# A change to a kernel

A Trainium2 kernel in raw Bass. Each change is traced through the code before it is run; then its result is given, and at the end why.

## The inputs

From the reference program:

~~~python
kernel_name = 'mk_gnn_ffn_d1_gnn_r8_44c12b'
~~~

The reference program's inputs, by name, type and shape:

~~~text
x: float32 [6250, 256]
src: int32 [106250]
dst: int32 [106250]
edge_type_400: int32 [106250]
L0_gnn_rel1: float32 [400, 256]
L0_gnn_W_in1: float32 [256, 256]
L0_gnn_W_out1: float32 [256, 256]
L0_gnn_W_loop1: float32 [256, 256]
L0_gnn_b1: float32 [256]
L0_gnn_rel2: float32 [400, 256]
L0_gnn_W_in2: float32 [256, 256]
L0_gnn_W_out2: float32 [256, 256]
L0_gnn_W_loop2: float32 [256, 256]
L0_gnn_b2: float32 [256]
L0_gnn_res: float32 [1]
L0_gnn_mu_w: float32 [256, 256]
L0_gnn_mu_b: float32 [256]
L0_ffn_Wr: float32 [256, 8]
L0_ffn_br: float32 [8]
L0_ffn_W1: float32 [8, 256, 512]
L0_ffn_b1: float32 [8, 512]
L0_ffn_W2: float32 [8, 512, 256]
L0_ffn_b2: float32 [8, 256]
L0_ffn_gamma: float32 [256]
L0_ffn_beta: float32 [256]
~~~

## The kernel

This version passes the check below. Parts that the changes do not touch are left out, as marked.

~~~python
from contextlib import ExitStack
import concourse.bass as bass
from concourse import mybir
ALU = mybir.AluOpType
ACT = mybir.ActivationFunctionType
F32 = mybir.dt.float32
I32 = mybir.dt.int32
U32 = mybir.dt.uint32
F32R = mybir.dt.float32r
AX_X = mybir.AxisListType.X
ds = bass.ds
P = 128
NODES, DIM = 6250, 256
# ... lines 14 to 20 left out
GROUP = 4
RING = 16
GROUPS_IN_RING = RING // GROUP
TILES_HALF = -(-HALF // (P * RING)) * RING
TILES = 2 * TILES_HALF
GROUPS = TILES // GROUP
STEPS = TILES // RING
WIN = 80
PAIRS = GROUPS // 2
assert PAIRS % 2 == 0 and GROUPS_IN_RING == 4
HOT_ACT = 2
CLEAR_AT = 32
WINDOWS = -(-NODES // WIN)
ACC_W = NODES_PAD
assert NODES - 1 + WIN <= ACC_W
FAR = 16384
RELS = 400
TYPE_ROWS = GROUPS // 2
assert TYPE_ROWS <= P
# ... lines 40 to 46 stand in the diff
TOP = 2
EPS = 1e-5
DEEP = 4
BUFS = 4
CAPACITY = float(-(-NODES * 5 // (4 * EXPERTS)))
def wait_past(eng, sem, value):
    if not isinstance(value, int) or value > 0:
        eng.wait_ge(sem, value)
def wait_apart(eng, sem, value, passed):
    if not isinstance(value, int) or value > 0:
        eng.wait_ge(sem, value)
        eng.sem_inc(passed, 1)
def over_chunks(eng, *stages, ring=2, deep=None):
    unroll = deep or ring
    def turn(c, step, q):
        for lag, stage in stages:
            if not isinstance(c, int) or 0 <= c - lag < CHUNKS:
# ... lines 64 to 88 left out
    def sem(self, name):
        self.sems.append(self.nc.alloc_semaphore(f"{self.name}_{name}"))
        return self.sems[-1]
# ... lines 92 to 103 left out
def phase_setup(nc, K, x, dst_tiles, src_tiles, res, emb, types):
    with ExitStack() as ctx:
        s = Scope(nc, ctx, "set")
        dst_i = s.sb("dst_i", [P, TILES], I32)
        types_i = s.sb("types_i", [P, 2 * GROUP * P], I32)
# ... lines 109 to 131 left out
        consts = s.sem("consts")
        zeroed = s.sem("zeroed")
        tables = s.sem("tables")
        chain = s.sem("chain")
# ... lines 136 to 153 left out
        passed = s.sem("passed")
        block = ctx.enter_context(nc.Block())
        @block.sync
        def _(sp):
            def load(c, b, n, d, m):
                wait_past(sp, emb_late, c + 1 - 2 * BUFS)
                sp.dma_start(x_rows[:, d], rows_of(x, c)).then_inc(x_in[d], 16)
            def store(c, b, n, d, m):
                sp.wait_ge(emb_late, c + 1)
                sp.dma_start(rows_of(emb, c), e_rows[:, b]).then_inc(stored[b], 16)
            over_chunks(sp, (0, load), (6, store), ring=BUFS, deep=2 * BUFS)
            sp.wait_ge(res_in, 16)
            sp.wait_ge(src_in, 16)
            for b in range(BUFS):
                sp.wait_ge(stored[b], 16 * -(-(CHUNKS - b) // BUFS))
        @block.gpsimd
        def _(pool):
            pool.memset(K["ident"][:], 0.0).then_inc(consts, 1)
            pool.memset(K["ones_r"][:].bitcast(F32), 1.0).then_inc(consts, 1)
            pool.iota(K["type_of"][:], [[P, RCHUNKS]], base=0, channel_multiplier=1,
                      allow_small_or_imprecise_dtypes=True).then_inc(consts, 1)
            pool.memset(K["minus_half"][:], -0.5).then_inc(consts, 1)
            pool.memset(K["eps"][:], EPS).then_inc(consts, 1)
            pool.memset(K["zeros"][:], 0.0).then_inc(consts, 1)
            pool.iota(K["node_iota"][:], [[1, WIN]], base=0, channel_multiplier=0,
                      allow_small_or_imprecise_dtypes=True).then_inc(consts, 1)
            pool.iota(half_at[:], [[ACC_W, 2], [0, PAIRS // 2]], base=0, channel_multiplier=0,
                      allow_small_or_imprecise_dtypes=True).then_inc(consts, 1)
            pool.wait_ge(consts, 8)
            pool.affine_select(out=K["ident"][:], in_=K["ident"][:], compare_op=ALU.not_equal, fill=1.0,
                               base=0, pattern=[[-1, P]], channel_multiplier=1).then_inc(consts, 1)
            def inverse_deviation(c, b, n):
                pool.wait_ge(mv_done, 2 * c + 2)
                wait_past(pool, emb_late, c + 1 - BUFS)
                pool.tensor_tensor(rstd[:, b], mv[:, b, :, 1], K["eps"][:], ALU.add).then_inc(rstd_done, 1)
                pool.tensor_tensor(minus_mean[:, b], mv[:, b, 1, 0:1], minus_one[:], ALU.mult).then_inc(turned_round, 1)
                pool.wait_ge(rstd_done, 2 * c + 1)
                pool.tensor_tensor(rstd[:, b], rstd[:, b], K["minus_half"][:, 0:2], ALU.pow).then_inc(rstd_done, 1)
                pool.wait_ge(rstd_done, 2 * c + 2)
                pool.wait_ge(turned_round, c + 1)
                pool.tensor_tensor(minus_mean[:, b], minus_mean[:, b], rstd[:, b, 1:2], ALU.mult).then_inc(centred, 1)
            def clear_degrees(c, b, n):
                pool.tensor_copy(K["deg"][:, ds(c * CHUNK, CHUNK)],
                                 K["zeros"][:].rearrange("p n k -> p (n k)")[:, 0:CHUNK]).then_inc(deg_zeroed, 1)
            pool.memset(minus_one[:], -1.0).then_inc(sign_made, 1)
            pool.wait_ge(sign_made, 1)
            over_chunks(pool, (0, inverse_deviation), (0, clear_degrees), ring=BUFS)
        @block.vector
        def _(dve):
            def lowest_and_highest(c, *place):
                if isinstance(c, int) and c == 1:
                    dve.wait_ge(tables, 1)
                    dve.scalar_tensor_tensor(real[:], K["dst"][:], float(FAR), K["dst"][:],
                                             ALU.is_lt, ALU.mult).then_inc(chain, 1)
                    dve.tensor_reduce(reach[:, 0], K["dst"][:].rearrange("p (g t) -> p g t", t=2 * GROUP), AX_X,
                                      ALU.min).then_inc(reached, 1)
                    dve.wait_ge(chain, 1)
                    dve.tensor_reduce(reach[:, 1], real[:].rearrange("p (g t) -> p g t", t=2 * GROUP), AX_X,
                                      ALU.max).then_inc(reached, 1)
            def of_all_rows(c, *place):
                if isinstance(c, int) and c == 5:
# ... lines 215 to 217 left out
                    for h, sign in enumerate((-1.0, 1.0)):
                        dve.wait_ge(ends_done, h + 1)
                        dve.tensor_scalar(spread[0:PAIRS, h], K["ident"][0:PAIRS, 0:PAIRS], ends[0:PAIRS, h:h + 1], sign,
                                          ALU.mult, ALU.mult).then_inc(spread_done, 1)
            def edge_tables(c, *place):
                if not isinstance(c, int) or c != 3:
                    return
                dve.wait_ge(widened, 1)
                dve.tensor_copy(span[:], gmax).then_inc(chain, 1)
                dve.tensor_tensor(K["dst_rel"][:].rearrange("p (g t) -> p g t", t=2 * GROUP),
                                  K["dst"][:].rearrange("p (g t) -> p g t", t=2 * GROUP),
                                  minus_gmin.unsqueeze(2).to_broadcast([P, PAIRS, 2 * GROUP]), ALU.add).then_inc(chain, 1)
                dve.tensor_tensor(acc_at[:], half_at[:], minus_gmin, ALU.subtract).then_inc(chain, 1)
                dve.tensor_copy(K["half_at"][:], half_at[:]).then_inc(chain, 1)
                dve.wait_ge(chain, 2)
                dve.tensor_tensor(span[:], span[:], minus_gmin, ALU.add).then_inc(chain, 1)
                dve.wait_ge(chain, 4)
                dve.tensor_copy(K["acc_at"][:], acc_at[:]).then_inc(chain, 1)
                dve.wait_ge(chain, 6)
# ... lines 237 to 245 stand in the diff
                dve.wait_ge(x_in[d], 16 * (m + 1))
                for j in range(2):
                    dve.bn_stats(stats[:, b, j], x_rows[:, d, j]).then_inc(stats_done, 1)
                wait_past(dve, emb_late, c + 1 - BUFS)
                for j in range(2):
                    wait_apart(dve, stats_done, 2 * c + 1 + j, passed)
                    dve.bn_aggr(mv[:, b, j], stats[:, b, j]).then_inc(mv_done, 1)
            def normalize(c, b, n, d, m):
                dve.wait_ge(rstd_done, 2 * c + 2)
                wait_past(dve, stored[b], 16 * n)
                wait_past(dve, tr_done, c + 1 - BUFS)
                dve.tensor_scalar(e_rows[:, b, 0], x_rows[:, d, 0], mv[:, b, 0, 0:1],
                                  rstd[:, b, 0:1], ALU.subtract, ALU.mult).then_inc(emb_done, 1)
            dve.wait_ge(consts, 9)
            over_chunks(dve, (0, moments), (1, normalize), (0, lowest_and_highest), (0, of_all_rows), (6, edge_tables),
                        ring=BUFS, deep=2 * BUFS)
        @block.tensor
        def _(pe):
            pe.wait_ge(consts, 9)
            def transpose(c, b, n):
                pe.wait_ge(emb_late, c + 1)
                wait_past(pe, copied, c + 1 - BUFS)
                for k in range(DC):
                    for j in range(2):
                        ins = pe.transpose(tr[b][:, k, j * P:(j + 1) * P],
                                           e_rows[:, b, j, k * P:(k + 1) * P], K["ident"][:])
                ins.then_inc(tr_done, 1)
            def turn_reach(c, *place):
                if isinstance(c, int) and c == 2:
                    pe.wait_ge(reached, 2)
                    for h in range(2):
                        ins = pe.transpose(turned[0:PAIRS, h], reach[:, h], K["ident"][:])
                    ins.then_inc(reach_turned, 1)
            def widen_ends(c, *place):
                if isinstance(c, int) and c == 2:
                    pe.wait_ge(spread_done, 2)
                    for h in range(2):
                        ins = pe.matmul(wide[:, h], K["ones_r"][0:PAIRS].bitcast(F32), spread[0:PAIRS, h], start=True,
                                        stop=True)
                    ins.then_inc(widened, 1)
            over_chunks(pe, (5, widen_ends), (0, transpose), (0, turn_reach), ring=BUFS)
        @block.scalar
        def _(act):
            act.dma_start(dst_i[:], dst_tiles).then_inc(dst_in, 16)
            act.dma_start(types_i[0:TYPE_ROWS], types.rearrange("(p k) -> p k", p=TYPE_ROWS)).then_inc(types_in, 16)
            act.dma_start(K["res"][:], res.partition_broadcast(P)).then_inc(res_in, 16)
            act.dma_start(K["src"][:], src_tiles).then_inc(src_in, 16)
            act.wait_ge(dst_in, 16)
            act.copy(K["dst"][:], dst_i[:]).then_inc(tables, 1)
            act.wait_ge(types_in, 16)
            act.copy(K["typ"][0:TYPE_ROWS], types_i[0:TYPE_ROWS]).then_inc(tables, 1)
            act.wait_ge(consts, 9)
            def normalize(c, b, n, d, m):
                act.wait_ge(centred, c + 1)
                act.wait_ge(emb_done, c + 1)
                act.activation(e_rows[:, b, 1], x_rows[:, d, 1], ACT.Identity, bias=minus_mean[:, b],
                               scale=rstd[:, b, 1:2]).then_inc(emb_late, 1)
            def copy(c, b, n, d, m):
                act.wait_ge(tr_done, c + 1)
                act.copy(columns(K, ds(c, 1)).rearrange("p o k n -> p (o k) n"), tr[b][:]).then_inc(copied, 1)
            def clear(c, b, n, d, m):
                act.copy(K["acc"][:, ds(c * CHUNK, CHUNK), :], K["zeros"][:]).then_inc(zeroed, 1)
            over_chunks(act, (1, normalize), (0, clear), (3, copy), ring=BUFS, deep=2 * BUFS)
def over_groups(eng, *stages, rolled=False):
    def turn(i, q):
        for lag, stage in stages:
            step = i + (q - lag) // GROUPS_IN_RING
            g = GROUPS_IN_RING * i + q - lag
            if not isinstance(g, int) or 0 <= g < GROUPS:
                stage(g, (q - lag) % GROUPS_IN_RING, step)
    apart = 2 if rolled else STEPS
# ... lines 317 to 325 left out
def phase_edges(nc, K, layer, nodes, rel, nodes_t, matrices):
    first = layer == 0
    with ExitStack() as ctx:
        s = Scope(nc, ctx, f"edge{layer}")
        rel_hi = s.sb("rel_hi", [P, RCHUNKS, DIM], F32R)
        rel_lo = s.sb("rel_lo", [P, FULL, DIM], F32R)
        pick = s.sb("pick", [P, P], F32R)
        hot = s.sb("hot", [P, 2, RCHUNKS, GROUP * P], F32R)
        w_raw = K["work"][:].rearrange("p a b f -> p (a b f)")
        xg = [w_raw.rearrange("p (t d) -> p t d", d=DIM), s.sb("xg", [P, RING // 2, DIM])[:]]
        rel_sb = xg[1][:, RING // 2 - RCHUNKS:, :]
        m_hi = s.sb("m_hi", [P, 2, GROUP, DIM + 2], F32R)
        m_lo = s.sb("m_lo", [P, 2, GROUP, DIM], F32R)
        sel = s.sb("sel", [P, GROUPS_IN_RING, GROUP * WIN + P - WIN], F32R)
        sums_sb = s.sb("sums_sb", [WIN, 2, DIM + 2])
        shifted = s.sb("shifted", [P, GROUP])
        win_base = s.sb("win_base", [P, 1])
        rg = [s.ps(f"rg{b}", [P, GROUP, DIM]) for b in range(2)]
        typ = [s.ps(f"typ{b}", [P, GROUP * P]) for b in range(2)]
        small = [s.ps(f"small{b}", [P, 512]) for b in range(2)]
        sums = [v[:, 0:DIM + 2] for v in small]
# ... lines 347 to 353 stand in the diff
        typ_done = s.sem("typ_done")
        gathered = [s.sem(f"gathered{q}") for q in range(GROUPS_IN_RING)]
        hot_done = s.sem("hot_done")
        distances = s.sem("distances")
        hot_act = s.sem("hot_act")
        rel_done = s.sem("rel_done")
        rel_tile = s.sem("rel_tile")
        messages = s.sem("messages")
        hi_done = s.sem("hi_done")
        lo_done = s.sem("lo_done")
        filled = s.sem("filled")
        summed = s.sem("summed")
        sums_copied = s.sem("sums_copied")
        turned = s.sem("turned")
        added = s.sem("added")
        win_step = s.sem("win_step")
        win_selected = s.sem("win_selected")
        win_summed = s.sem("win_summed")
        win_added = s.sem("win_added")
        passed = s.sem("passed")
        matrices_in = s.sem("matrices_in")
        if first:
            columns_out = s.sem("columns_out")
            cleared = s.sem("cleared")
        block = ctx.enter_context(nc.Block())
        @block.sync
# ... lines 380 to 390 stand in the diff
                                 columns(K, chunks).rearrange("p c k n -> p c (k n)")).then_inc(columns_out, 16)
            sp.wait_ge(messages, GROUPS - 2)
            for k, matrix in enumerate(matrices):
                sp.dma_start(w_raw[:, k * DC * DIM:(k + 1) * DC * DIM].rearrange("p (c m) -> p c m", c=DC),
                             matrix.rearrange("(c p) m -> p c m", p=P)).then_inc(matrices_in, 16)
            sp.wait_ge(matrices_in, 16 * len(matrices))
            if first:
                sp.wait_ge(columns_out, 16 * CHUNKS // 5)
        @block.gpsimd
        def _(pool):
            def gather(g, q, i):
                if isinstance(g, int) and g == GROUPS_IN_RING - 1:
                    pool.wait_ge(rel_split, 3)
                for t in range(GROUP):
                    if t < GROUP - 1:
                        wait_past(pool, rel_tile, (GROUP - 1) * (g - 2) + t + 1)
                    else:
                        wait_past(pool, rel_done, g - 1)
                    at = K["src"][:, GROUP * g + t:GROUP * g + t + 1]
                    pool.indirect_dma_start(xg[q // 2][:, GROUP * (q % 2) + t, :], None, nodes,
# ... lines 411 to 413 left out
        def _(act):
            def high(g, q, i):
                act.wait_ge(messages, g + 1)
                act.copy(m_hi[:, q % 2, :, 0:DIM], rg[q % 2][:]).then_inc(hi_done, 1)
            def distance(g, q, i):
                act.wait_ge(typ_done, g + 1)
                for c in range(HOT_ACT):
                    act.activation(hot[:, q % 2, c], typ[q % 2][:], ACT.Abs,
                                   bias=K["minus_type"][:, c:c + 1]).then_inc(distances, 1)
            def one_hot(g, q, i):
                for c in range(HOT_ACT):
                    act.wait_ge(distances, HOT_ACT * g + c + 1)
                    ins = act.activation(hot[:, q % 2, c], hot[:, q % 2, c].bitcast(F32), ACT.Relu,
# ... lines 427 to 437 left out
                if first and CLEAR_AT <= g < CLEAR_AT + CHUNKS:
                    clear(g - CLEAR_AT)
            def later(stage):
                def run(g, q, i):
                    if not isinstance(g, int) or g > 0:
                        stage(g, q, i)
                return run
            distance(0, 0, 0)
            one_hot(0, 0, 0)
            widest = act.value_load(K["span"][0:1, 0:1], min_val=0, max_val=2 * FAR)
            with act.If(widest >= WIN):
                if first:
                    for c in range(CHUNKS):
                        clear(c)
                over_groups(act, (0, later(distance)), (2, high), (0, later(one_hot)), rolled=True)
            with act.Else():
# ... lines 454 to 460 stand in the diff
                for c in range(HOT_ACT, RCHUNKS):
                    ins = dve.tensor_scalar(hot[:, q % 2, c], typ[q % 2][:], K["type_of"][:, c:c + 1], None,
                                            ALU.is_equal)
                ins.then_inc(hot_done, 1)
            def one_hot_later(g, q, i):
                if not isinstance(g, int) or g > 0:
                    one_hot(g, q, i)
            def message(g, q, i):
                at = slice(GROUP * (q % 2), GROUP * (q % 2 + 1))
                dve.wait_ge(gathered[q], 16 * GROUP * (i + 1))
                dve.wait_ge(rel_done, g + 1)
                dve.tensor_tensor(rg[q % 2][:], xg[q // 2][:, at, :], rg[q % 2][:], ALU.mult).then_inc(messages, 1)
            def low(g, q, i):
                dve.wait_ge(hi_done, g + 1)
                dve.tensor_tensor(m_lo[:, q % 2], rg[q % 2][:], m_hi[:, q % 2, :, 0:DIM].bitcast(F32),
                                  ALU.subtract).then_inc(lo_done, 1)
            def select(out, dst):
                return dve.tensor_tensor(out, K["node_iota"][:].unsqueeze(1).to_broadcast([P, GROUP, WIN]),
                                         dst.unsqueeze(2).to_broadcast([P, GROUP, WIN]), ALU.is_equal)
            def add(b, base, acc_at):
                part = K["acc"][:, ds(acc_at, WIN), :]
                ins = dve.tensor_tensor(part, part, sums_t[b][:, 0:DC, :].rearrange("p k n -> p n k"), ALU.add)
                if first:
                    part = K["deg"][:, ds(base, WIN)]
                    ins = dve.tensor_tensor(part, part, sums_t[b][:, DC, :], ALU.add)
                return ins
            def short():
                def one_window(g, q, i):
                    select(sel_at(q, 0, GROUP * WIN).rearrange("p (t n) -> p t n", n=WIN),
                           K["dst_rel"][:, ds(GROUP * g, GROUP)])
                def add_window(g, q, i):
# ... lines 492 to 500 left out
                    add(q // 2, acc_at - half_at, acc_at).then_inc(added, 1)
                over_groups(dve, (2, message), (2, one_window), (4, add_window), (2, low), (0, one_hot_later))
            def long():
# ... lines 504 to 510 left out
                        dve.tensor_copy(pick[0:TYPE_ROWS], K["ident"][0:TYPE_ROWS, ds(2 * i + q // 2, 1)]
                                        .to_broadcast([TYPE_ROWS, P])).then_inc(picked, 1)
                def all_windows(g, q, i):
                    half_at = dve.value_load(K["half_at"][0:1, ds(2 * i + q // 2, 1)], min_val=0, max_val=ACC_W)
                    dve.memset(win_base[:], -float(WIN)).then_inc(win_step, 1)
                    with dve.Fori(0, WINDOWS) as w:
                        dve.wait_ge(win_step, g * (2 * WINDOWS + 1) + 2 * w + 1)
                        dve.tensor_scalar(win_base[:], win_base[:], float(WIN), None, ALU.add).then_inc(win_step, 1)
                        dve.wait_ge(win_step, g * (2 * WINDOWS + 1) + 2 * w + 2)
                        dve.tensor_scalar(shifted[:], K["dst"][:, ds(GROUP * g, GROUP)], win_base[:, 0:1], None,
                                          ALU.subtract).then_inc(win_step, 1)
                        dve.wait_ge(win_step, g * (2 * WINDOWS + 1) + 2 * w + 3)
                        select(sel_at(q, 0, GROUP * WIN).rearrange("p (t n) -> p t n", n=WIN),
                               shifted[:]).then_inc(win_selected, 1)
                        dve.wait_ge(win_summed, g * WINDOWS + w + 1)
                        add(0, w * WIN, half_at + w * WIN).then_inc(win_added, 1)
                over_groups(dve, (0, pick_row), (2, message), (2, low), (0, one_hot_later), (3, all_windows),
# ... lines 528 to 540 stand in the diff
            widest = dve.value_load(K["span"][0:1, 0:1], min_val=0, max_val=2 * FAR)
            with dve.If(widest >= WIN):
                long()
            with dve.Else():
                short()
        @block.tensor
        def _(pe):
            def spread_types(g, q, i):
                if isinstance(g, int):
                    row = K["ident_r"][0:TYPE_ROWS, g // 2:g // 2 + 1].to_broadcast([TYPE_ROWS, P])
                else:
                    pe.wait_ge(picked, 2 * i + q // 2 + 1)
                    row = pick[0:TYPE_ROWS, :]
                pe.matmul(typ[q % 2][:], row, K["typ"][0:TYPE_ROWS, q % 2 * GROUP * P:(q % 2 + 1) * GROUP * P],
                          start=True, stop=True).then_inc(typ_done, 1)
            def spread_later(g, q, i):
                if not isinstance(g, int) or g > 1:
                    spread_types(g, q, i)
            def relation_rows(g, q, i):
                if isinstance(g, int) and g == 0:
                    pe.wait_ge(rel_split, 3)
# ... lines 562 to 573 stand in the diff
                def one_window(g, q, i):
                    pe.wait_ge(lo_done, g + 1)
                    for t in range(GROUP):
                        lhs = sel_at(q, t, P)
                        pe.matmul(sums[q // 2][:], lhs, m_hi[:, q % 2, t, :], start=(q % 2 == 0 and t == 0), stop=False)
                        ins = pe.matmul(sums[q // 2][:, 0:DIM], lhs, m_lo[:, q % 2, t, :], start=False,
                                        stop=(q % 2 == 1 and t == GROUP - 1))
                    if q % 2 == 1:
                        ins.then_inc(summed, 1)
                def turn_over(g, q, i):
                    if q % 2 == 0:
                        return
                    pe.wait_ge(sums_copied, g // 2 + 1)
                    for k in range(DC):
                        ins = pe.transpose(sums_t[q // 2][:, k, :], sums_sb[:, q // 2, k * P:(k + 1) * P],
                                           K["ident"][0:WIN, 0:WIN])
                    if first:
                        ins = pe.transpose(sums_t[q // 2][:, DC, :],
# ... lines 592 to 595 left out
            def long():
                def sum_window(q):
                    for k in range(DC):
                        for part in (m_hi, m_lo):
                            for t in range(GROUP):
                                ins = pe.matmul(sums_t[0][:, k, :], part[:, q % 2, t, k * P:(k + 1) * P],
                                                sel_at(q, t, WIN), start=(part is m_hi and t == 0),
                                                stop=(part is m_lo and t == GROUP - 1))
                    if first:
                        for t in range(GROUP):
                            ins = pe.matmul(sums_t[0][:, DC, :], K["ones_r"][:], sel_at(q, t, WIN),
                                            start=(t == 0), stop=(t == GROUP - 1))
# ... lines 608 to 624 left out
def phase_dense(nc, K, layer, prev_t, next_t, next_rows, b, tail=None):
    first = layer == 0
    with ExitStack() as ctx:
# ... lines 628 to 632 left out
        rows = work[:, 1].rearrange("p b (j d) -> p b j d", j=2)
# ... lines 634 to 645 left out
        halves = [slice(k * n_mat * DC * DIM // 2, (k + 1) * n_mat * DC * DIM // 2) for k in range(2)]
# ... lines 647 to 701 left out
        def part(k, c):
            return K["ln_parts"][:, k, ds(c, 1)].rearrange("p o k n -> p (o k) n")
        block = ctx.enter_context(nc.Block())
        def low_part(eng, h, c, b):
            eng.wait_ge(scaled_hi, 2 * c + h + 1)
            wait_past(eng, lin_done, c - 1)
            eng.tensor_tensor(scaled[1][:, b, h], sums(h, c).rearrange("p n k -> p k n"),
                              scaled[0][:, b, h].bitcast(F32), ALU.subtract).then_inc(scaled_lo[h], 1)
        @block.sync
        def _(sp):
# ... lines 712 to 726 left out
            def store_rows(c, b, n, d, m):
                sp.wait_ge(rows_done, c + 1)
                sp.dma_start(rows_of(next_rows, c), rows[:, b]).then_inc(rows_out[b], 16)
            def store_x2(c, b, n, d, m):
# ... lines 731 to 733 left out
                sp.dma_start(rows_of(xl_dram, c, parts(c)), rows[:, b, 0:parts(c)]).then_inc(rows_out[b], 16)
# ... lines 735 to 749 left out
        def _(pool):
            def previous_low(c, b, n, d, m):
                pool.wait_ge(prev_hi, c + 1)
                wait_past(pool, lin_done, c - 1)
                pool.tensor_tensor(prev_parts[1][:, b], prev[:, d], prev_parts[0][:, b].bitcast(F32),
                                   ALU.subtract).then_inc(prev_lo, 1)
# ... lines 756 to 762 left out
            def inverse_deviation(c, b, n, d, m):
                pool.wait_ge(mv_done, 2 * c + parts(c))
                wait_past(pool, rows_done, c - 1)
                at = slice(0, parts(c))
                pool.tensor_tensor(rstd[:, b, at], mv[:, b, at, 1], K["eps"][:, at], ALU.add).then_inc(rstd_done, 1)
                pool.tensor_tensor(minus_mean[:, b, at], mv[:, b, at, 0], minus_one[:, at], ALU.mult)\
# ... lines 769 to 773 left out
                pool.tensor_tensor(minus_mean[:, b, at], minus_mean[:, b, at], rstd[:, b, at], ALU.mult)\
                    .then_inc(centred, 1)
            def add_bias(c, b, n, d, m):
# ... lines 777 to 779 left out
                pool.tensor_tensor(xb[:, d], xb[:, d], mub_sb[:].unsqueeze(1).to_broadcast([P, 2, DIM]),
                                   ALU.add).then_inc(xb_done, 1)
            def h_low(c, b, n, d, m):
                pool.wait_ge(h_hi, c + 1)
                wait_past(pool, mu_done, c - 1)
                at = slice(0, width(c))
                pool.tensor_tensor(h_parts[1][:, b, :, at], h_t[:, b, :, at], h_parts[0][:, b, :, at].bitcast(F32),
                                   ALU.subtract).then_inc(h_lo, 1)
            over_chunks(pool, (0, previous_low), (4, inverse_deviation), (2, h_low), (2, add_bias), deep=DEEP)
        @block.vector
        def _(dve):
            def clamp(a, z):
                at = slice(a * CHUNK, z * CHUNK)
# ... lines 793 to 795 left out
            def scale(c, b, n, d, m):
# ... lines 797 to 801 left out
                for h in range(2):
                    dve.tensor_tensor(sums(h, c), sums(h, c), degrees(c).unsqueeze(2).to_broadcast([P, CHUNK, DC]),
                                      ALU.mult).then_inc(scaled_done, 1)
# ... lines 805 to 810 left out
            def combine(c, b, n, d, m):
                dve.wait_ge(lin_done, c + 1)
                wait_past(dve, h_lo, c - 1)
                at = slice(0, width(c))
                dve.tensor_tensor(h_t[:, b, :, at], lin[b][:, :, at],
                                  degrees(c)[:, at].unsqueeze(1).to_broadcast([P, DC, width(c)]),
                                  ALU.mult).then_inc(normed, 1)
                dve.wait_ge(normed, c + 1)
                dve.tensor_tensor(h_t[:, b, :, at], h_t[:, b, :, at], own[b][:, :, at], ALU.add).then_inc(combined, 1)
            def residual(c, b, n, d, m):
                dve.wait_ge(tanh_done, DC * c + DC)
                at = slice(0, width(c))
                dve.scalar_tensor_tensor(h_t[:, b, :, at], h_t[:, b, :, at], K["res"][:, 0:1], prev[:, d, :, at],
                                         ALU.mult, ALU.add).then_inc(h_done, 1)
            def moments(c, b, n, d, m):
                dve.wait_ge(mu_done, c + 1)
                dve.wait_ge(xb_done, c + 1)
                at = slice(0, parts(c))
                dve.tensor_tensor(x2[:, d, at], xb[:, d, at], mu[b][:, at], ALU.add).then_inc(x2_done, 1)
# ... lines 830 to 836 left out
            def columns_low(c, b, n, d, m):
                dve.wait_ge(cols_hi, c + 1)
                at = slice(0, width(c))
                dve.tensor_tensor(part(1, c)[:, :, at], tr[b][:, :, at], part(0, c)[:, :, at].bitcast(F32),
                                  ALU.subtract).then_inc(cols_lo, 1)
            def weights_low(c, *place):
                if isinstance(c, int) and c == 0:
                    for k, half in enumerate(halves):
                        dve.wait_ge(w_hi, k + 1)
                        dve.tensor_tensor(w[1][:].rearrange("p a c m -> p (a c m)")[:, half], w_raw[:, half],
                                          w[0][:].rearrange("p a c m -> p (a c m)")[:, half].bitcast(F32),
                                          ALU.subtract).then_inc(w_lo, 1)
# ... lines 849 to 854 left out
        def _(pe):
            pe.wait_ge(w_lo, 2)
            def linear(c, b, n, d, m):
# ... lines 858 to 864 left out
                at = slice(0, width(c))
                for o in range(DC):
                    cols = slice(o * P, (o + 1) * P)
# ... lines 868 to 892 left out
            def to_columns(c, b, n, d, m):
                pe.wait_ge(rows_done, c + 1)
                wait_past(pe, cols_lo, c - 1)
                for k in range(DC):
                    for j in range(parts(c)):
                        ins = pe.transpose(tr[b][:, k, j * P:(j + 1) * P], rows[:, b, j, k * P:(k + 1) * P],
# ... lines 899 to 905 left out
        def _(act):
# ... lines 907 to 930 left out
            def h_high(c, b, n, d, m):
                act.wait_ge(h_done, c + 1)
                wait_past(act, mu_done, c - 1)
                at = slice(0, width(c))
                act.copy(h_parts[0][:, b, :, at], h_t[:, b, :, at]).then_inc(h_hi, 1)
            def normalize(c, b, n, d, m):
# ... lines 937 to 939 left out
                for j in range(parts(c)):
                    ins = act.activation(rows[:, b, j], x2[:, d, j], ACT.Identity, bias=minus_mean[:, b, j:j + 1],
# ... lines 942 to 947 left out
            def tanh(c, b, n, d, m):
# ... lines 949 to 956 left out
                at = slice(0, width(c))
# ... lines 958 to 960 left out
            def copy_rows(c, b, n, d, m):
                act.wait_ge(tr_done, c + 1)
                wait_past(act, rows_out[b], 16 * n)
                act.copy(rows[:, b, 0:parts(c)], tr[b][:, 0:parts(c)]).then_inc(rows_done, 1)
            def copy_columns(c, b, n, d, m):
# ... lines 966 to 969 left out
                at = slice(0, width(c))
# ... lines 971 to 973 left out
                act.copy(part(0, c)[:, :, at], tr[b][:, :, at]).then_inc(cols_hi, 1)
# ... lines 975 to 980 left out
def phase_ffn(nc, K, x2_dram, xl_dram, W1, b1, W2, b2, gamma, beta, out):
    with ExitStack() as ctx:
# ... lines 983 to 986 left out
        def carve(*shape, part):
# ... lines 988 to 991 left out
            at = part[:, used:used + size]
# ... lines 993 to 995 left out
        w1 = [carve(TOP, DC, HID, part=area) for _ in range(2)]
        w2 = [carve(TOP, HC, DIM, part=area), K["w2_lo"][:]]
# ... lines 998 to 1000 left out
        w2_raw = carve(TOP, HC, DIM, part=work)
        w1_raw = carve(TOP, DC, HID, part=work)
        used = 0
        y = carve(2, 2, DIM, part=work)
        o = carve(2, 2, DIM, part=work)
        full = carve(2, U // 2, CHUNK, part=work)
# ... lines 1007 to 1017 left out
        one = s.sb("one", [P, 8])
# ... lines 1019 to 1062 left out
        def _(sp):
# ... lines 1064 to 1074 left out
            def load(c, b, n):
                wait_past(sp, o_done, c - 1)
                at = slice(0, parts(c))
# ... lines 1078 to 1086 left out
        def _(pool):
            pool.wait_ge(small_in, 32)
            pool.wait_ge(weighted, 4)
            def add_bias(c, b, n):
                pool.wait_ge(rows_in[b], 32 * (n + 1))
                at = slice(0, parts(c))
                for v, k in ((xl, 2), (x2, 1)):
                    pool.tensor_tensor(v[:, b, at], v[:, b, at], affine[:, k].unsqueeze(1).to_broadcast([P, parts(c), DIM]),
                                       ALU.add).then_inc(biased, 1)
            def inverse_deviation(c, b, n):
                at = slice(0, parts(c))
                pool.wait_ge(mv_done, 2 * c + parts(c))
                wait_past(pool, z_done, 2 * c - 2)
                pool.tensor_tensor(rstd[:, b, at], mv[:, b, at, 1], K["eps"][:, at], ALU.add).then_inc(rstd_done, 1)
# ... lines 1101 to 1104 left out
        def _(dve):
# ... lines 1106 to 1111 left out
            link(dve.tensor_reduce(mean[:], K["node_sums"][:], AX_X, ALU.add))
            dve.tensor_copy(mean_b, mean[:].unsqueeze(2).to_broadcast([P, DC, P])).then_inc(mean_ready, 1)
            dve.wait_ge(logits_done, 1)
            link(dve.scalar_tensor_tensor(lg[:], route[:, 0:EXPERTS], 1.0 / NODES, K["br"][:], ALU.mult, ALU.add))
            def softmax(turn):
                link(dve.tensor_reduce(one[:, 0:1], lg[:], AX_X, ALU.max))
                dve.tensor_scalar(lg[:], lg[:], one[:, 0:1], None, ALU.subtract).then_inc(shifted, 1)
                dve.wait_ge(exp_done, turn)
                link(dve.tensor_reduce(one[:, 1:2], ex[:], AX_X, ALU.add))
                link(dve.reciprocal(one[:, 2:3], one[:, 1:2]))
                link(dve.tensor_scalar(rw[:], ex[:], one[:, 2:3], None, ALU.mult))
            softmax(1)
            link(dve.tensor_scalar(cap[:], rw[:], float(NODES), CAPACITY, ALU.mult, ALU.max))
            link(dve.reciprocal(cap[:], cap[:]))
            link(dve.scalar_tensor_tensor(lg[:], cap[:], CAPACITY, rw[:], ALU.mult, ALU.mult))
# ... lines 1127 to 1129 left out
            dve.tensor_tensor(lg[:, 0:1], top[:, 1:2], top[:, 0:1], ALU.subtract).then_inc(shifted, 1)
            dve.wait_ge(exp_done, 3)
            link(dve.tensor_scalar(one[:, 3:4], ex[:, 0:1], 1.0, None, ALU.add))
            link(dve.reciprocal(w_top[:, 0:1], one[:, 3:4]))
            link(dve.tensor_tensor(w_top[:, 1:2], ex[:, 0:1], w_top[:, 0:1], ALU.mult))
            for k in range(TOP):
                for half in range(2):
                    dve.wait_ge(w1_hi, 2 * k + half + 1)
                    at = slice(half * HID // 2, (half + 1) * HID // 2)
                    dve.tensor_tensor(w1[1][:, k, :, at], w1_raw[:, k, :, at], w1[0][:, k, :, at].bitcast(F32),
                                      ALU.subtract).then_inc(w1_lo, 1)
            dve.wait_ge(experts_in, 64)
            for k in range(TOP):
                dve.tensor_scalar(w2_raw[:, k], w2_raw[:, k], w_top[:, k:k + 1], None, ALU.mult).then_inc(weighted, 1)
            dve.tensor_scalar(affine[:, 2], b2_sb[:, 0], w_top[:, 0:1], None, ALU.mult).then_inc(weighted, 1)
            dve.wait_ge(weighted, 3)
            dve.scalar_tensor_tensor(affine[:, 2], b2_sb[:, 1], w_top[:, 1:2], affine[:, 2], ALU.mult,
                                     ALU.add).then_inc(weighted, 1)
            def w2_low(c, *place):
                if isinstance(c, int) and c == 0:
                    dve.wait_ge(w2_split, 1)
                    dve.tensor_tensor(w2[1], w2_raw, w2[0].bitcast(F32), ALU.subtract).then_inc(w2_split, 1)
            def low(half):
                def stage(c, b, n):
                    dve.wait_ge(hid_hi, 2 * c + half + 1)
                    at = slice(half * U // 2, (half + 1) * U // 2)
                    to = slice(0, width(c))
                    dve.tensor_tensor(hid[1][:, b, at, to], full[:, half, :, to], hid[0][:, b, at, to].bitcast(F32),
                                      ALU.subtract).then_inc(hid_lo, 1)
                return stage
            def moments(c, b, n):
                dve.wait_ge(down_done, c + 1)
                dve.wait_ge(biased, 2 * c + 2)
                at = slice(0, parts(c))
                dve.tensor_tensor(y[:, b, at], down[b][:, at], xl[:, b, at], ALU.add).then_inc(y_done, 1)
# ... lines 1165 to 1170 left out
            def finish(c, b, n):
                dve.wait_ge(rstd_done, 2 * c + 2)
                at = slice(0, parts(c))
                for j in range(parts(c)):
                    dve.tensor_scalar(y[:, b, j], y[:, b, j], mv[:, b, j, 0:1], rstd[:, b, j:j + 1],
                                      ALU.subtract, ALU.mult).then_inc(z_done, 1)
                dve.wait_ge(z_done, 2 * c + parts(c))
                dve.tensor_tensor(y[:, b, at], y[:, b, at], affine[:, 0].unsqueeze(1).to_broadcast([P, parts(c), DIM]),
                                  ALU.mult).then_inc(g_done, 1)
                dve.wait_ge(g_done, c + 1)
                wait_past(dve, stored[b], 16 * n)
                dve.tensor_tensor(o[:, b, at], y[:, b, at], x2[:, b, at], ALU.add).then_inc(o_done, 1)
            over_chunks(dve, (2, moments), (0, low(0)), (2, finish), (0, low(1)), (0, w2_low))
        @block.tensor
        def _(pe):
# ... lines 1186 to 1189 left out
            def widen(c, b, n):
                for u in range(U):
# ... lines 1192 to 1194 left out
                    for k in range(DC):
                        ins = product(pe, up[u % 4][:, 0:width(c)],
                                      [w[:, u // HC, k, (u % HC) * P:(u % HC + 1) * P] for w in w1],
                                      [K["ln_parts"][:, part, ds(c, 1), k, 0:width(c)].rearrange("p o n -> p (o n)")
                                       for part in range(2)],
# ... lines 1200 to 1214 left out
        def _(act):
# ... lines 1216 to 1221 left out
            for k in range(TOP):
                act.wait_ge(w1_in[k], 16)
                for half in range(2):
                    at = slice(half * HID // 2, (half + 1) * HID // 2)
# ... lines 1226 to 1242 left out
            def high(half):
                def stage(c, b, n):
                    act.wait_ge(gelu_done, U * c + (half + 1) * U // 2)
                    wait_past(act, down_done, c - 1)
                    to = slice(0, width(c))
# ... lines 1248 to 1250 left out
def build(nc, a, out):
# ... lines 1252 to 1257 left out
    with ExitStack() as ctx:
        K = {}
        def keep(name, shape, dt=F32):
            K[name] = ctx.enter_context(nc.sbuf_tensor(name, shape, dt))
        for name, shape, alias, alias_shape in (("acc", [P, 2 * ACC_W, DC], "ln_parts", [P, 2, CHUNKS, DC, CHUNK]),
                                                ("deg", [P, ACC_W], "in_deg", [P, ACC_W])):
            at = -(-nc.sbuf_base // 32) * 32
            keep(name, shape)
            K[alias] = nc.alloc_sbuf_tensor_at(alias, alias_shape, F32R, offset=at)
            assert nc.sbuf_base == at + 4 * shape[1] * (shape[2] if len(shape) == 3 else 1)
        at = -(-nc.sbuf_base // 32) * 32
        keep("work", [P, 2, 2, DC * CHUNK])
        K["w2_lo"] = nc.alloc_sbuf_tensor_at("w2_lo", [P, TOP, HC, DIM], F32R, offset=at)
        assert nc.sbuf_base == at + 4 * 4 * DC * CHUNK and TOP * HC * DIM == 4 * DC * CHUNK
        keep("ident", [P, P])
        keep("ones_r", [P, P], F32R)
# ... lines 1274 to 1279 stand in the diff
        keep("node_iota", [P, WIN])
        keep("res", [P, 1])
        keep("node_sums", [P, DC, CHUNKS])
        with ExitStack() as edge_tables:
            for name, shape, dt in (("dst", [P, TILES], F32), ("dst_rel", [P, TILES], F32),
                                    ("acc_at", [P, PAIRS], I32),
                                    ("half_at", [P, PAIRS], I32), ("span", [P, 1], I32),
                                    ("src", [P, TILES], I32), ("typ", [P, 2 * GROUP * P], F32R)):
                K[name] = edge_tables.enter_context(nc.sbuf_tensor(name, shape, dt))
            phase_setup(nc, K, a["x"], a["dst"], a["src"], a["L0_gnn_res"], emb, a["edge_type_400"])
            phase_edges(nc, K, 0, emb, a["L0_gnn_rel1"], emb_t,
                        (a["L0_gnn_W_in1"], a["L0_gnn_W_out1"], a["L0_gnn_W_loop1"]))
            phase_dense(nc, K, 0, emb_t, h_t, h, a["L0_gnn_b1"])
            phase_edges(nc, K, 1, h, a["L0_gnn_rel2"], None,
                        (a["L0_gnn_W_in2"], a["L0_gnn_W_out2"], a["L0_gnn_W_loop2"], a["L0_gnn_mu_w"]))
        keep("wr", [P, DC, EXPERTS])
        keep("br", [P, EXPERTS])
# ... lines 1297 to 1324 left out
~~~

## The check

Each version is built for the chip and then run in the instruction-level simulator with its race detector on. The run must end, and the outputs must be finite and agree with the reference within bounds. A version can fail by a data race, a semaphore race, a deadlock, NaN or inf, wrong values, a read of memory that it has not written, or a refusal by the build. The simulator fills memory that was never written with NaN and refuses most reads of bytes that still belong to an earlier tile.

## Change 1, to the kernel above

~~~diff
--- before.py
+++ after.py
@@ -40,7 +40,9 @@
 FULL = RELS // P
 REST = RELS - FULL * P
 RCHUNKS = FULL + 1
-assert 0 < REST and 2 * REST <= P
+ROWS = 32
+BANK_TILES = 2
+assert 2 * REST == ROWS
 HID = 512
 HC = HID // P
 EXPERTS = 8
@@ -237,9 +239,17 @@
                 dve.tensor_reduce(span_max[:], span[:], AX_X, ALU.max).then_inc(chain, 1)
                 dve.wait_ge(chain, 8)
                 dve.tensor_copy(K["span"][:], span_max[:]).then_inc(chain, 1)
-                dve.tensor_scalar(K["type_of"][32:64, FULL:], K["type_of"][32:64, FULL:], -32.0, None,
-                                  ALU.add).then_inc(chain, 1)
-                dve.wait_ge(chain, 10)
+                for t in range(1, P // ROWS):
+                    at = slice(t * ROWS, (t + 1) * ROWS)
+                    dve.tensor_scalar(K["type_of"][at, FULL:], K["type_of"][at, FULL:], -float(t * ROWS), None,
+                                      ALU.add).then_inc(chain, 1)
+                dve.wait_ge(chain, 8 + P // ROWS)
+                dve.tensor_scalar(K["minus_low"][:], K["type_of"][:, FULL:], float(RELS), -1.0, ALU.is_ge,
+                                  ALU.mult).then_inc(chain, 1)
+                dve.wait_ge(chain, 9 + P // ROWS)
+                dve.scalar_tensor_tensor(K["type_of"][:, FULL:], K["minus_low"][:], float(REST), K["type_of"][:, FULL:],
+                                         ALU.mult, ALU.add).then_inc(chain, 1)
+                dve.wait_ge(chain, 10 + P // ROWS)
                 dve.tensor_scalar(K["minus_type"][:], K["type_of"][:], -1.0, None, ALU.mult).then_inc(chain, 1)
                 dve.tensor_copy(K["ident_r"][:], K["ident"][:]).then_inc(chain, 1)
             def moments(c, b, n, d, m):
@@ -347,7 +357,6 @@
         sums_t = [v[:, 512 - (DC + 1) * WIN:].rearrange("p (k n) -> p k n", n=WIN) for v in small]
         def sel_at(q, t, width):
             return sel[:, q, t * WIN:t * WIN + width]
-        rel_zero = s.sem("rel_zero")
         rel_in = s.sem("rel_in")
         rel_split = s.sem("rel_split")
         picked = s.sem("picked")
@@ -380,11 +389,10 @@
         def _(sp):
             sp.dma_start(rel_sb[:, 0:FULL, :], rel[0:FULL * P, :].rearrange("(c p) d -> p c d", p=P))\
               .then_inc(rel_in, 16)
-            sp.wait_ge(rel_zero, 1)
-            for at in (0, 32):
+            for at in range(0, P, REST):
                 sp.dma_start(rel_sb[at:at + REST, FULL, :], rel[FULL * P:RELS, :]).then_inc(rel_in, 16)
             if first:
-                sp.wait_ge(rel_in, 48)
+                sp.wait_ge(rel_in, 16 * (1 + P // REST))
                 for at in range(0, CHUNKS, 5):
                     chunks = slice(at, at + 5)
                     sp.dma_start(nodes_t[chunks].rearrange("c p f -> p c f"),
@@ -454,7 +462,6 @@
                 over_groups(act, (0, later(distance)), (2, high), (0, later(one_hot)), (3, copy_sums), (0, clear_one))
         @block.vector
         def _(dve):
-            dve.memset(rel_sb[:, FULL, :], 0.0).then_inc(rel_zero, 1)
             dve.memset(sel[:].bitcast(F32), 0.0).then_inc(filled, 1)
             def one_hot(g, q, i):
                 dve.wait_ge(distances, HOT_ACT * (g + 1))
@@ -528,13 +535,13 @@
                             rolled=True)
                 dve.wait_ge(win_added, GROUPS * WINDOWS + 1)
             one_hot(0, 0, 0)
-            dve.wait_ge(rel_in, 48)
+            dve.wait_ge(rel_in, 16 * (1 + P // REST))
             dve.tensor_copy(rel_hi[:], rel_sb).then_inc(rel_split, 1)
             dve.wait_ge(rel_split, 1)
             dve.tensor_tensor(rel_lo[:], rel_sb[:, 0:FULL, :], rel_hi[:, 0:FULL, :].bitcast(F32),
                               ALU.subtract).then_inc(rel_split, 1)
-            dve.tensor_tensor(rel_hi[32:32 + REST, FULL, :], rel_sb[32:32 + REST, FULL, :],
-                              rel_hi[32:32 + REST, FULL, :].bitcast(F32), ALU.subtract).then_inc(rel_split, 1)
+            dve.scalar_tensor_tensor(rel_hi[:, FULL, :], rel_hi[:, FULL, :].bitcast(F32), K["minus_low"][:],
+                                     rel_sb[:, FULL, :], ALU.mult, ALU.add).then_inc(rel_split, 1)
             dve.memset(m_hi[:, :, :, DIM:].bitcast(F32), 0.0).then_inc(filled, 1)
             dve.wait_ge(filled, 2)
             dve.memset(m_hi[:, :, :, DIM:DIM + 1].bitcast(F32), 1.0).then_inc(filled, 1)
@@ -562,12 +569,19 @@
                     pe.wait_ge(filled, 3)
                 pe.wait_ge(hot_done, g + 1)
                 pe.wait_ge(hot_act, g + 1)
-                for t in range(GROUP):
-                    for c in range(RCHUNKS):
-                        for part in (rel_hi, rel_lo) if c < FULL else (rel_hi,):
-                            ins = pe.matmul(rg[q % 2][:, t, :], hot[:, q % 2, c, t * P:(t + 1) * P], part[:, c, :],
-                                            start=(c == 0 and part is rel_hi), stop=(c == FULL))
-                    if t < GROUP - 1:
+                for both in ((0, 2), (1, 3)):
+                    for t in both:
+                        for c in range(FULL):
+                            for part in (rel_hi, rel_lo):
+                                ins = pe.matmul(rg[q % 2][:, t, :], hot[:, q % 2, c, t * P:(t + 1) * P], part[:, c, :],
+                                                start=(c == 0 and part is rel_hi), stop=False)
+                        if t == both[0]:
+                            ins.then_inc(rel_tile, 1)
+                    for t in both:
+                        rows = slice(t // BANK_TILES * ROWS, (t // BANK_TILES + 1) * ROWS)
+                        ins = pe.matmul(rg[q % 2][:, t, :], hot[rows, q % 2, FULL, t * P:(t + 1) * P],
+                                        rel_hi[rows, FULL, :], start=False, stop=True)
+                    if both[0] == 0:
                         ins.then_inc(rel_tile, 1)
                 ins.then_inc(rel_done, 1)
             def short():
@@ -1274,6 +1288,7 @@
         keep("ident_r", [P, P], F32R)
         keep("type_of", [P, RCHUNKS])
         keep("minus_type", [P, RCHUNKS])
+        keep("minus_low", [P, 1])
         keep("minus_half", [P, 2])
         keep("eps", [P, 2])
         keep("zeros", [P, CHUNK, DC])
~~~

### Trace

**Step 1. The hunks.**
- Constants: `ROWS = 32`, `BANK_TILES = 2`, an assert on REST.
- `edge_tables`: three block shifts of `type_of`'s last column, new `minus_low`, a correction, and later `chain` waits.
- Semaphore `rel_zero` is removed.
- SP: eight 16-row loads into `rel_sb[:, FULL]`; the `rel_in` wait changes.
- DVE: the memset of `rel_sb` is removed.
- DVE: the `rel_in` wait changes, and the residual is formed over all partitions of `rel_hi[:, FULL]`.
- PE `relation_rows`: tiles go in pairs (0,2), (1,3); the last chunk contracts over 32 rows only; `rel_tile` increments move.
- `keep("minus_low", [P, 1])`.

**Step 2. Constants.** RELS = 400 gives FULL = 3, REST = 16, RCHUNKS = 4. `2 * REST == ROWS` is 32 == 32, so the assert holds.

**Step 3. Does `chain` reach each wait?** `real` makes 1. In `edge_tables`, `span`, `dst_rel`, `acc_at` and `half_at` make 5, the add on `span` 6, `K["acc_at"]` 7, `span_max` 8 and `K["span"]` 9. The old shift made 10, which agrees with the old `wait_ge(chain, 10)`. The new loop t = 1, 2, 3 makes 10, 11, 12. The wait is 8 + 4 = 12, so all three shifts are finished. `minus_low` makes 13 and the wait is 13. The correction makes 14 and the wait is 14. `minus_type` and `ident_r` end at 16. Each read of a just-written column has a wait on its writer, as VectorE's same-engine read-after-write needs. The shifts touch disjoint partitions 32:64, 64:96 and 96:128.

**Step 4. Values of the tables.** The iota gives `type_of[p, 3] = 384 + p`. After the shifts it is 384 + (p mod 32), so 384 to 415. For p = 5 it is 389, `is_ge` 400 gives 0, and `minus_low` = 0. For p = 21 it is 405, `minus_low` = -1, and -1 * 16 + 405 = 389. For p = 127 it is 415, then 399. Each 32-row block thus names types 384..399 twice, high half first. `minus_type` is formed after the wait on 14, and `ident_r` is untouched. All operands are [P, 1] SBUF fp32 with immediates, or in-place with one identical pattern.

**Step 5. Is all of `rel_sb` written without the memset?** `range(0, 128, 16)` gives 0, 16, ..., 112. Eight loads write all 128 partitions of chunk 3 with rel[384:400], and the first load writes chunks 0..2. The memset's only companion wait, `sp.wait_ge(rel_zero, 1)`, leaves with it. The increments total 16 * 9 = 144, and both waits are 16 * (1 + 8) = 144. That is the full count of every DMA on the semaphore, so shared partial increments cannot satisfy it early. No byte is left NaN before `tensor_copy(rel_hi[:], rel_sb)`.

**Step 6. The residual.** The copy makes `rel_split` 1 and is waited for. The next instruction reads `rel_hi[:, 0:FULL]` only, so the third may overwrite chunk 3 without clashing. For p = 5 it writes hi * 0 + value, which rounds again to hi. For p = 21 it writes value - hi, the low part. Both go to an F32R output, as the rounding copy does. `minus_low` is a [P, 1] pointer scalar starting at partition 0, as do both tensors, so the two-quadrant hang cannot arise. It was written in the setup block, before this block, and is a kept tensor, so layer 1 also finds it. `rel_split` ends at 3, which PE and the gather of g = 3 wait for. That gather fills xg[1] slots 4..7, exactly the bytes of `rel_sb`; its wait on 3 covers both readers.

**Step 7. Is the 32-row contraction right?** DVE writes `hot[:, q % 2, 3]` on all partitions by comparison with `type_of[:, 3]`. A type of 389 sets rows 5 and 21 of block 0, and 37 and 53 of block 1. For t = 0 or 1, `rows` is 0:32, giving hi + lo. For t = 2 or 3, `rows` is 32:64, giving the same sum once. A type below 384 sets none. Both operands start at the same partition, 0 or 32, which is a legal row tile. The output covers all 128 partitions, so the column tile is 0.

**Step 8. Do concurrent row tiles share a bank?** `rg[b]` is 4 * 256 * 4 = 4096 bytes, two banks. It is the first of the PSUM tensors allocated here, and the printed eight banks (4 + 2 + 2) fill PSUM. Tiles 0 and 1 lie in bank 0 of the pair, tiles 2 and 3 in bank 1. In the first pass, the row tile at 0 writes bank 0 and the row tile at 32 writes bank 1. The Trainium skill's PSUM page makes different row tiles in one bank the error, and here the banks differ. The second pass has t = 1 and t = 3, again banks 0 and 1. Between passes stand six full-height matmuls per tile, which use all row groups.

**Step 9. Do the start flags wipe an open sum?** Trip one: t = 0 starts in bank 0 and runs six matmuls, t = 2 starts in bank 1 and runs six, then t = 0 and t = 2 get their last ones with `start=False`. Only then does t = 1 start, clearing bank 0's bits; tile 0 is already finished and its data is not cleared. t = 3 likewise follows finished tile 2. If the order had been 0, 1 before the small matmuls, tile 0's last add would have overwritten; the pairing (0,2) avoids that.

**Step 10. `rel_tile` and its waiters.** The first pass increments after t = 0's full chunks and after t = 2's small matmul. The second increments after t = 1's full chunks, and the final `ins` carries only `rel_done`. That is three per group, matching `(GROUP - 1) * (g - 2) + t + 1`. Could the earlier first increment let a gather overwrite unread rows? Gather g replaces rows read by message g-4. Any matmul of group g-2 reuses `rg[q % 2]`, last held by g-4. For that the `lo_done` wait in `one_window` serves, if it stands ahead in PE order. The PE stage order is left out, but the diff does not alter it, and the old first increment also rested on it. For g = 4, t = 0 the wait is 7, inside group 2. MATMULs complete in program order, so `rel_done` from t = 3 also covers t = 1, and DVE's `message` reads finished banks. PE never waits on the gather of g there, so no cycle appears.

**Step 11. Space.** `minus_low` takes one 32-byte slot. The edge-count lines are left out, so the full sum cannot be formed; the growth is tiny. The `sbuf_base` asserts printed stand before this tensor.

**Step 12. Weighing.** No count, value or bank disagrees. The riskiest new access is the pair of 32-row matmuls that may run at once; `t // BANK_TILES` ties each row tile to its own bank and closes it. What remains is the unseen stage order and space margin. The forecast is that the version passes.

Verdict before the run: it passes the check (chance of passing: 88 in 100).

### Result

The version passed the check.

## Why change 1 passed

A near version failed with a data race:

~~~text
RaceCondition: Serialization hazard (Pool instruction with Q7 core 2 writing SBUF partitions 32-47 then Pool instruction with Q7 core 0 writing SBUF partitions 32-47): the earlier instruction is Pool instruction #8 and engine Pool is only synchronized with Pool instructions through #4 when the current instruction issues; two Q7 cores both reading, or both writing, the same 16 SBUF partitions at the same time can corrupt data and hang the Pool engine (seen on trn2 hardware). Make the Pool engine wait for the earlier instruction's completion before it issues the current one.
Earlier instruction:
[cut]
~~~

From that version to this one (the hunks that bear on the fault; 5 others are left out):

~~~diff
--- before.py
+++ after.py
@@ -173,9 +173,6 @@
             pool.memset(K["ident"][:], 0.0).then_inc(consts, 1)
             pool.memset(K["ones_r"][:].bitcast(F32), 1.0).then_inc(consts, 1)
-            pool.iota(K["type_of"][:, 0:FULL], [[P, FULL]], base=0, channel_multiplier=1,
+            pool.iota(K["type_of"][:], [[P, RCHUNKS]], base=0, channel_multiplier=1,
                       allow_small_or_imprecise_dtypes=True).then_inc(consts, 1)
-            for t in range(GROUP):
-                pool.iota(K["type_of"][t * ROWS:(t + 1) * ROWS, FULL:], [[P, 1]], base=FULL * P, channel_multiplier=1,
-                          allow_small_or_imprecise_dtypes=True).then_inc(consts, 1)
             pool.memset(K["minus_half"][:], -0.5).then_inc(consts, 1)
             pool.memset(K["eps"][:], EPS).then_inc(consts, 1)
@@ -185,5 +182,5 @@
             pool.iota(half_at[:], [[ACC_W, 2], [0, PAIRS // 2]], base=0, channel_multiplier=0,
                       allow_small_or_imprecise_dtypes=True).then_inc(consts, 1)
-            pool.wait_ge(consts, 12)
+            pool.wait_ge(consts, 8)
             pool.affine_select(out=K["ident"][:], in_=K["ident"][:], compare_op=ALU.not_equal, fill=1.0,
                                base=0, pattern=[[-1, P]], channel_multiplier=1).then_inc(consts, 1)
@@ -243,10 +240,15 @@
                 dve.wait_ge(chain, 8)
                 dve.tensor_copy(K["span"][:], span_max[:]).then_inc(chain, 1)
+                for t in range(1, P // ROWS):
+                    at = slice(t * ROWS, (t + 1) * ROWS)
+                    dve.tensor_scalar(K["type_of"][at, FULL:], K["type_of"][at, FULL:], -float(t * ROWS), None,
+                                      ALU.add).then_inc(chain, 1)
+                dve.wait_ge(chain, 8 + P // ROWS)
                 dve.tensor_scalar(K["minus_low"][:], K["type_of"][:, FULL:], float(RELS), -1.0, ALU.is_ge,
                                   ALU.mult).then_inc(chain, 1)
-                dve.wait_ge(chain, 10)
+                dve.wait_ge(chain, 9 + P // ROWS)
                 dve.scalar_tensor_tensor(K["type_of"][:, FULL:], K["minus_low"][:], float(REST), K["type_of"][:, FULL:],
                                          ALU.mult, ALU.add).then_inc(chain, 1)
-                dve.wait_ge(chain, 11)
+                dve.wait_ge(chain, 10 + P // ROWS)
                 dve.tensor_scalar(K["minus_type"][:], K["type_of"][:], -1.0, None, ALU.mult).then_inc(chain, 1)
                 dve.tensor_copy(K["ident_r"][:], K["ident"][:]).then_inc(chain, 1)
~~~

The change makes the last column of `type_of` repeat the same values in each 32-row block. The easiest break was writing those blocks on Pool.

The near version did that with `pool.iota(K["type_of"][t * ROWS:(t + 1) * ROWS, FULL:], ...)` and no wait until `pool.wait_ge(consts, 12)`. Q7 cores count from the operand's start partition. The t = 1 iota therefore uses core 0 for partitions 32-47, where a start-0 instruction uses core 2. The message reports exactly those two cores. Core 0 on partitions 32-47 means an operand that starts at partition 32, and of the printed Pool instructions only the t = 1 iota does. The earlier instruction starts at partition 0; the cut text does not name it.

The rule, that two Q7 cores must not both write (or both read) the same 16 partitions at once, comes from the message. The Trainium skill's GPSIMD page adds only that consecutive Pool instructions are no barrier between cores.

Here Pool keeps one iota over `K["type_of"][:]`, starting at partition 0. The blocks are shifted by `dve.tensor_scalar(K["type_of"][at, FULL:], ...)`, after `dve.wait_ge(consts, 9)`. The shifts run on DVE, which has no Q7 cores, so the Q7 hazard cannot arise from them. The DVE reads that follow are held by `chain` waits of 12, 13 and 14.

The trace in hindsight. The forecast was right. Steps 3 and 4 decided it: the recount of `chain` gives 12, 13 and 14 as traced, and the table values hold. The trace did not ask what making the blocks on Pool would do or how Q7 cores map to them, nor did it quote the `consts` wait between the iota and the shifts.

Step 6 is false in "covers both readers": `rel_sb` has three, the copy, the subtraction for `rel_lo` and the `scalar_tensor_tensor`. `rel_split` at 3 covers all three.

Step 10 rested on the left-out stage order and step 11 on an unformed space total. The pass settles both for the simulator and the build. Row tiles running together on a chip were not run.

To carry over. When a table is built in partition blocks, check which engine writes them. Pool instructions with different start partitions can put different Q7 cores on the same 16 partitions where their operands overlap in partitions, and when both write (or both read) them, they need a completion wait or an explicit drain between them.
